# A change to a kernel

A Trainium2 kernel in raw Bass. Each change is traced through the code before it is run; then its result is given, and at the end why.

## The inputs

From the reference program:

~~~python
kernel_name = 'mk_vit_tower_cls_d1_tok_img1024_r4_01a92c'
~~~

The reference program's inputs, by name, type and shape:

~~~text
x: float32 [16, 96, 96, 3]
cls_tok: float32 [1, 1, 256]
L0_tok_W_proj: float32 [256, 768]
L0_tok_b_proj: float32 [256]
L0_tok_pos_emb: float32 [36, 256]
L0_attn_Wq: float32 [256, 256]
L0_attn_Wk: float32 [256, 256]
L0_attn_Wv: float32 [256, 256]
L0_attn_Wo: float32 [256, 256]
L0_attn_bo: float32 [256]
L0_attn_betas: float32 [1, 4, 1, 1]
L0_attn_mem: float32 [4, 64, 64]
L0_attn_z: float32 [4, 64, 1]
L0_ffn_ln_gamma: float32 [256]
L0_ffn_ln_beta: float32 [256]
L0_ffn_router_w: float32 [8, 256]
L0_ffn_w12: float32 [8, 2048, 256]
L0_ffn_w3: float32 [8, 256, 1024]
~~~

## The kernel

This version passes the check below. Parts that the changes do not touch are left out, as marked.

~~~python
from contextlib import ExitStack
import numpy as np
import concourse.bass as bass
from concourse import mybir
F32 = mybir.dt.float32
F32R = mybir.dt.float32r
BF16 = mybir.dt.bfloat16
U32 = mybir.dt.uint32
ALU = mybir.AluOpType
ACT = mybir.ActivationFunctionType
AX_X = mybir.AxisListType.X
P = 128
D = 256
KD = D // P
IMAGES, SIDE, PATCH, CHANNELS = 16, 96, 16, 3
NPATCH = (SIDE // PATCH) ** 2
S = NPATCH + 1
T = IMAGES * S
KE = PATCH * PATCH * CHANNELS // P
IMG_PER_GROUP = P // S
G_ROWS = IMG_PER_GROUP * S
GROUPS = -(-T // G_ROWS)
ROWS = [min(G_ROWS, T - g * G_ROWS) for g in range(GROUPS)]
HEADS, HD = 4, 64
HALF = T // 2
EXPERTS, TOPK = 8, 2
F = 1024
FC = F // P
CAP = -(-T * TOPK * 5 // (4 * EXPERTS))
CW = 192
TAIL = CW - P
PAIRS = EXPERTS // 2
EPS = 1e-5
W12_PARTS = 4
W12_PART = KD * 2 * F // W12_PARTS
FAR = 4096.0
MASKED = -3.0e38
def vit_tower(nc, xT, wpT, pos_cls, bias_rows, wqkvoT, bo, betas, mem_diag, z4, gamma, beta, routerT, w12T, w3T,
              c_mask, c_before, c_ident, c_slots, c_token, c_dup, c_head, out):
    with ExitStack() as ctx:
        def sb(name, shape, dt=F32):
            return ctx.enter_context(nc.sbuf_tensor(name, shape, dt))
        def sem(name):
            return ctx.enter_context(nc.semaphore(name))
        bank = [ctx.enter_context(nc.psum_tensor(f"bank{i}", [P, 512], F32)) for i in range(8)]
        slot_iota = sb("slot_iota", [G_ROWS, CW])
        expert_iota = sb("expert_iota", [G_ROWS, EXPERTS])
        token_plus1 = sb("token_plus1", [G_ROWS, GROUPS])
        dup_far = sb("dup_far", [P, 2])
        h2 = sb("h2", [P, GROUPS, D])
        xn_hi = sb("xn_hi", [G_ROWS, GROUPS, D], F32R)
        xn_lo = sb("xn_lo", [G_ROWS, GROUPS, D], F32R)
        logits = sb("logits", [G_ROWS, GROUPS, EXPERTS])
        top = sb("top", [G_ROWS, GROUPS, 8])
        top_i = sb("top_i", [G_ROWS, GROUPS, 8], U32)
        top_f = sb("top_f", [G_ROWS, GROUPS, 8])
        hot0 = sb("hot0", [G_ROWS, GROUPS, EXPERTS])
        hot1 = sb("hot1", [G_ROWS, GROUPS, EXPERTS])
# ... lines 59 to 65 left out
        wt1 = sb("wt1", [G_ROWS, EXPERTS, GROUPS])
        info = sb("info", [G_ROWS, EXPERTS, GROUPS, 4], F32R)
        w12 = [sb(f"w12_{b}", [P, KD * 2 * F]) for b in range(2)]
        w3 = [sb(f"w3_{b}", [P, FC * D]) for b in range(2)]
        def split_buffers(b):
            return [sb(f"{n}_{b}", [P, size], F32R) for n, size in
                    (("w12_hi", KD * 2 * F), ("w12_lo", KD * 2 * F), ("w3_hi", FC * D), ("w3_lo", FC * D))]
        w_split = [split_buffers(0)]
        dense = ExitStack()
        def sb1(name, shape, dt=F32):
            return dense.enter_context(nc.sbuf_tensor(name, shape, dt))
# ... lines 77 to 80 left out
        mask_bf = sb1("mask_bf", [G_ROWS, G_ROWS], BF16)
        mask = sb1("mask", [G_ROWS, G_ROWS])
        before = sb1("before", [G_ROWS, G_ROWS])
        ones = sb1("ones", [G_ROWS, G_ROWS])
        x_flat = sb1("x_flat", [P, GROUPS * KE * G_ROWS])
        x_sb = x_flat[:, :].rearrange("p (g k c) -> p g k c", g=GROUPS, k=KE)
        x_taken = [0]
        def in_x_space(rows, a, b, c):
            start = x_taken[0]
            x_taken[0] += a * b * c
            return x_flat[0:rows, start:start + a * b * c].rearrange("p (a b c) -> p a b c", a=a, b=b)
        wp_sb = sb1("wp_sb", [P, KE, D])
        w_sb = sb1("w_sb", [P, 4, KD, D])
# ... lines 94 to 134 left out
        pick = sb("pick", [G_ROWS, GROUPS, CW], F32R)
        xb = sb("xb", [P, KD, 2, CW], F32R)
        hi_lo = sb("hi_lo", [P, 2, CW])
        gate_sum = sb("gate_sum", [P, 2, CW])
        up_sum = sb("up_sum", [P, 4, CW])
        sg = sb("sg", [P, 2, CW])
        hid = sb("hid", [P, 4, CW])
        hid_hi = [sb(f"hid_hi{b}", [P, FC, CW], F32R) for b in range(2)]
        hid_lo = [sb(f"hid_lo{b}", [P, FC, CW], F32R) for b in range(2)]
        slot_raw = [sb(f"slot_raw{b}", [P, 2, 4]) for b in range(2)]
        slot_row = sb("slot_row", [P, 2])
        slot_far = sb("slot_far", [P, 2])
        w_slot = [sb(f"w_slot{b}", [P, 2]) for b in range(2)]
        slot_token = [sb(f"slot_token{b}", [P, 2], U32) for b in range(2)]
        yw = [h2[:, n, :] for n in range(4)]
        in_embed = sem("in_embed")
        in_x = [sem(f"in_x{g}") for g in range(GROUPS)]
        in_ident = sem("in_ident")
        in_pos = sem("in_pos")
        pos_done = sem("pos_done")
        in_attn = sem("in_attn")
        in_ffn = sem("in_ffn")
        consts_set = sem("consts_set")
        embed_done = sem("embed_done")
# ... lines 159 to 208 left out
        info_done = sem("info_done")
        dve_step = sem("dve_step")
        w12_in = [sem(f"w12_in{b}") for b in range(2)]
        w3_in = [sem(f"w3_in{b}") for b in range(2)]
        pick_done = sem("pick_done")
        gather_done = sem("gather_done")
        xb_done = sem("xb_done")
        slots_in_psum = sem("slots_in_psum")
        slots_taken = sem("slots_taken")
        slots_stage = sem("slots_stage")
        slots_done = sem("slots_done")
        gu_done = sem("gu_done")
        hi_lo_out = sem("hi_lo_out")
        silu_done = sem("silu_done")
        w12_hi_done = sem("w12_hi_done")
        w12_lo_done = [sem(f"w12_lo_done_{who}") for who in ("dve", "pool")]
        w3_hi_done = sem("w3_hi_done")
        w3_lo_done = sem("w3_lo_done")
        hid_hi_done = sem("hid_hi_done")
# ... lines 228 to 234 left out
        def cols(g):
            return slice(g * G_ROWS, g * G_ROWS + ROWS[g])
        WIDE = [(m, n) for m in range(2) for n in range(2)]
        def half(n):
            return slice(n * HALF, (n + 1) * HALF)
        S_BANK = ((0, 1), (2, 3))
        PT_BANK = 4
        PV_BANK, WO_BANK = 5, 6
        ROUTER_BANK = 7
        PLACE_BANK = 3
        block = ctx.enter_context(nc.Block())
        @block.sync
        def _(sp):
            for n in range(4):
                sp.sem_inc(summed[n], 1)
                sp.sem_inc(yw_free[n], 1)
            for s in range(2):
                sp.sem_inc(yw_done[s], 1)
            sp.sem_inc(hid_lo_done, 4)
            for g in range(GROUPS):
                sp.dma_start(x_sb[:, g, :, :], xT[g]).then_inc(in_x[g], 16)
                if g == 0:
                    sp.dma_start(pos[:, :], pos_cls).then_inc(in_pos, 16)
                    sp.dma_start(bias[:, :], bias_rows).then_inc(in_pos, 16)
            sp.dma_start(mask[:, :], c_mask).then_inc(in_attn, 16)
            sp.dma_start(bo_b[:, :], bo.partition_broadcast(G_ROWS)).then_inc(in_attn, 16)
            sp.dma_start(gate[:, :], betas.partition_broadcast(G_ROWS)).then_inc(in_attn, 16)
            sp.dma_start(z_sb[:, :, :], z4).then_inc(in_attn, 16)
            sp.dma_start(mem_bd[:, :, :], mem_diag).then_inc(in_attn, 16)
            sp.dma_start(head_rows[:, :, :], c_head).then_inc(in_attn, 16)
            for b in range(2):
                sp.dma_start(w12[b][:, :], w12T[b]).then_inc(w12_in[b], 16)
                sp.dma_start(w3[b][:, :], w3T[b]).then_inc(w3_in[b], 16)
                if b == 0:
                    sp.dma_start(gamma_b[:, :], gamma.partition_broadcast(G_ROWS)).then_inc(in_ffn, 16)
                    sp.dma_start(beta_b[:, :], beta.partition_broadcast(G_ROWS)).then_inc(in_ffn, 16)
                    sp.dma_start(router_sb[:, :, :], routerT).then_inc(in_ffn, 16)
                    sp.dma_start(before[:, :], c_before).then_inc(in_ffn, 16)
                    sp.dma_start(slot_iota[:, :], c_slots.partition_broadcast(G_ROWS)).then_inc(in_ffn, 16)
                    sp.dma_start(expert_iota[:, :], c_slots[0:EXPERTS].partition_broadcast(G_ROWS)).then_inc(in_ffn, 16)
                    sp.dma_start(token_plus1[:, :], c_token).then_inc(in_ffn, 16)
                    sp.dma_start(dup_far[:, :], c_dup).then_inc(in_ffn, 16)
            for g in range(GROUPS):
                sp.wait_ge(h2_done, g + 1)
                sp.dma_start(out[g * G_ROWS:g * G_ROWS + ROWS[g], :], h2[0:ROWS[g], g, :]).then_inc(h2_stored, 16)
            with sp.Fori(1, PAIRS) as i:
                for b in range(2):
                    sp.wait_ge(w12_lo_done[0], 4 * i + 2 * (b + 1) - 4)
                    sp.wait_ge(w12_lo_done[1], 4 * i + 2 * (b + 1) - 4)
                    sp.dma_start(w12[b][:, :], w12T[bass.ds(2 * i + b, 1)].rearrange("o p n -> (o p) n")).then_inc(w12_in[b], 16)
                    sp.wait_ge(w3_lo_done, 2 * i + b + 1 - 2)
                    sp.dma_start(w3[b][:, :], w3T[bass.ds(2 * i + b, 1)].rearrange("o p n -> (o p) n")).then_inc(w3_in[b], 16)
            for n in range(4):
                sp.wait_ge(scattered[n], 16 * PAIRS)
            sp.wait_ge(h2_stored, 16 * GROUPS)
        @block.tensor
        def _(pe):
            E_BANK, T_BANK, V_BANK = (0, 1), (2, 3), (4, 5)
            def embed(g):
                R = ROWS[g]
# ... lines 295 to 303 left out
            def turn_hn(g):
                R = ROWS[g]
# ... lines 306 to 313 left out
            def value(g):
                R = ROWS[g]
# ... lines 316 to 331 left out
            QK_BANK = (0, 1, 6, 7)
# ... lines 333 to 341 left out
            def memory_den():
                pe.wait_ge(v_done, GROUPS)
                for g in range(GROUPS):
                    R = ROWS[g]
                    for m in range(2):
                        if g == 0 or cols(g - 1).stop <= HALF < cols(g).stop:
                            pe.wait_ge(sq_done, (1 if g == 0 else 2) + 2 * m)
                        mm = pe.matmul(bank[4][0:R, g * HEADS:(g + 1) * HEADS], sqT[:, m, cols(g)], z_sb[:, m, :],
                                       start=(m == 0), stop=(m == 1))
                mm.then_inc(den_in_psum, 1)
            def memory_turn():
                pe.wait_ge(den_done, 1)
                for g in range(GROUPS):
                    R = ROWS[g]
                    b, c = g // (GROUPS // 2), g % (GROUPS // 2) * G_ROWS
                    tr = pe.transpose(bank[4 + b][0:2 * HEADS, c:c + R],
                                      den_split[0:R, g, :, :].bitcast(F32).rearrange("p s h -> p (s h)"), ident[0:R, 0:R])
                tr.then_inc(denT_in_psum, 1)
# ... lines 360 to 369 left out
            def score(g):
                R = ROWS[g]
                if g >= 2:
                    pe.wait_ge(exp_done, g - 1)
                for hh in range(2):
                    pe.matmul(bank[S_BANK[g % 2][hh]][0:R, 0:2 * R].rearrange("p (h c) -> p h c", h=2), ident_bf[:, 0:R],
                              mask_bf[:, 0:R].unsqueeze(1).broadcast_to([G_ROWS, 2, R]), start=True, stop=False, skip_group_check=True)
                for hd in range(HEADS):
                    rows = slice(HD * (hd % 2), HD * (hd % 2) + HD)
# ... lines 379 to 381 left out
            def turn_probs(g):
                R = ROWS[g]
# ... lines 384 to 391 left out
            def attend(g):
                R = ROWS[g]
# ... lines 394 to 401 left out
            def project(g):
                R = ROWS[g]
                pe.wait_ge(ao_done, g + 1)
                if g >= 1:
                    pe.wait_ge(h2_done, g)
                for k in range(2):
                    mm = pe.matmul(bank[WO_BANK][0:R, 0:D], aoT[:, g % 2, k, 0:R], w_sb[:, 3, k, :],
                                   start=(k == 0), stop=(k == 1))
                mm.then_inc(wo_done, 1)
            def turn_xn(g):
                R = ROWS[g]
                pe.wait_ge(xn_done, g + 1)
                if g >= 1:
                    pe.wait_ge(logits_read, g)
                for k in range(KD):
                    tr = pe.transpose(bank[ROUTER_BANK][:, k * P:k * P + R], xn[0:R, g, k * P:(k + 1) * P], ident[0:R, 0:R])
                tr.then_inc(xnT_in_psum, 1)
            def route(g):
                R = ROWS[g]
                pe.wait_ge(xnT_done, g + 1)
                for k in range(KD):
                    mm = pe.matmul(bank[ROUTER_BANK][0:R, 2 * P:2 * P + EXPERTS], xnT[:, g % 2, k, 0:R],
                                   router_sb[:, k, :], start=(k == 0), stop=(k == KD - 1))
                mm.then_inc(logits_in_psum, 1)
# ... lines 426 to 437 left out
            for g in range(GROUPS - 1):
                later = GROUPS - 1 - g
                pe.matmul(bank[PLACE_BANK][0:G_ROWS, (g + 1) * EXPERTS:GROUPS * EXPERTS].rearrange("p (g e) -> p g e", e=EXPERTS),
                          ones[:, :], hot[:, g:g + 1, :].broadcast_to([G_ROWS, later, EXPERTS]),
                          start=(g == 0), stop=False, skip_group_check=True)
            pe.wait_ge(hot_done, 2)
            mm = pe.matmul(bank[PLACE_BANK][0:G_ROWS, 0:GROUPS * EXPERTS], before[:, :],
                           hot[:, :, :].rearrange("p g e -> p (g e)"), start=False, stop=True, skip_group_check=True)
            mm.then_inc(count_done, 1)
            def gather(i, b):
                pe.wait_ge(pick_done, 2 * (2 * i + b) + 1)
                for k in range(KD):
                    for part, x in enumerate((xn_hi, xn_lo)):
                        for g in range(GROUPS):
                            if k == 0 and part == 0 and g == GROUPS // 2:
                                pe.wait_ge(pick_done, 2 * (2 * i + b) + 2)
                            R = ROWS[g]
                            mm = pe.matmul(bank[4 + k][:, part * CW:(part + 1) * CW], x[0:R, g, k * P:(k + 1) * P],
                                           pick[0:R, g, :], start=(g == 0), stop=(g == GROUPS - 1))
                    mm.then_inc(gather_done, 1)
            def slot_info(i, b):
                for s in range(2):
                    o = bank[5][:, 2 * CW + 4 * s:2 * CW + 4 * s + 4]
                    for g in range(GROUPS):
                        R = ROWS[g]
                        mm = pe.matmul(o, pick[0:R, g, s * TAIL:s * TAIL + P],
                                       info[0:R, bass.ds(2 * i + b, 1), g, :].rearrange("p o c -> p (o c)"),
                                       start=(g == 0), stop=(g == GROUPS - 1))
                mm.then_inc(slots_in_psum, 1)
            def weights_ready(i, b):
                pe.wait_ge(w12_hi_done, W12_PARTS * (2 * i + b + 1))
                for n in range(2):
                    pe.wait_ge(w12_lo_done[n], W12_PARTS // 2 * (2 * i + b + 1))
            def gate_up(i, b, fc):
                hi, lo = (w.rearrange("p (k f) -> p k f", k=KD) for w in (w_split[b][0][:, :], w_split[b][1][:, :]))
                for part in range(2):
                    n = 2 * (fc % 2) + part
                    pe.wait_ge(summed[n], 4 * (2 * i + b) + fc // 2 + 1)
                    ws = slice(part * F + fc * P, part * F + (fc + 1) * P)
                    both, o = bank[n][:, 0:2 * CW], bank[n][:, 0:CW]
                    for k in range(KD):
                        tokens = xb[:, k, :, :].rearrange("p s c -> p (s c)")
                        if k < KD - 1:
                            pe.matmul(both, hi[:, k, ws], tokens, start=(k == 0), stop=False, skip_group_check=True)
                            pe.matmul(o, lo[:, k, ws], xb[:, k, 0, :], start=False, stop=False, skip_group_check=True)
                        else:
                            pe.matmul(o, lo[:, k, ws], xb[:, k, 0, :], start=False, stop=False, skip_group_check=True)
                            mm = pe.matmul(both, hi[:, k, ws], tokens, start=False, stop=True, skip_group_check=True)
                    mm.then_inc(gu_done, 1)
            def down(e, b, fc):
                hi, lo = (w.rearrange("p (f d) -> p f d", f=FC) for w in (w_split[b][2][:, :], w_split[b][3][:, :]))
                if fc == 0:
                    pe.wait_ge(w3_hi_done, e + 1)
                    pe.wait_ge(w3_lo_done, e + 1)
                    for s in range(2):
                        pe.wait_ge(yw_done[s], e + 1)
                pe.wait_ge(hid_hi_done, FC * e + fc + 1)
                pe.wait_ge(hid_lo_done, 4 + FC * e + fc + 1)
                for s in range(2):
                    o = bank[6 + s][:, 0:D]
                    slots = slice(s * TAIL, s * TAIL + P)
                    pe.matmul(o, hid_hi[b][:, fc, slots], hi[:, fc, :], start=(fc == 0), stop=False)
                    pe.matmul(o, hid_hi[b][:, fc, slots], lo[:, fc, :], start=False, stop=False)
                    mm = pe.matmul(o, hid_lo[b][:, fc, slots], hi[:, fc, :], start=False, stop=(fc == FC - 1))
                    if fc == FC - 1:
                        mm.then_inc(y_done, 1)
            def expert(i, b, first=False, last=False):
                pe.wait_ge(xb_done, 2 * (2 * i + b) + 2)
                slot_info(i, b)
                weights_ready(i, b)
                for fc in range(FC):
                    gate_up(i, b, fc)
                    if not first and fc % 2 == 1:
                        down(2 * i + b - 1, 1 - b, fc // 2)
                if not last:
                    gather(i + b, 1 - b)
                if not first:
                    for fc in range(FC // 2, FC):
                        down(2 * i + b - 1, 1 - b, fc)
            pe.wait_ge(xn_hi_done, GROUPS)
            pe.wait_ge(xn_lo_done, GROUPS)
            gather(0, 0)
            pe.wait_ge(info_done, 1)
            expert(0, 0, first=True)
            with pe.Fori(0, PAIRS - 1) as i:
                expert(i, 1)
                expert(i + 1, 0)
            expert(PAIRS - 1, 1, last=True)
            for fc in range(FC):
                down(EXPERTS - 1, 1, fc)
        @block.scalar
        def _(act):
            act.dma_start(wp_sb[:, :, :], wpT).then_inc(in_embed, 16)
            act.dma_start(ident[:, :], c_ident).then_inc(in_ident, 16)
            act.dma_start(w_sb[:, :, :, :], wqkvoT).then_inc(in_attn, 16)
            def copy_hnT(g):
                R = ROWS[g]
                act.wait_ge(hnT_in_psum, g + 1)
                act.activation(hnT[:, :, cols(g)], bank[2 + g % 2][:, 0:2 * P].rearrange("p (k c) -> p k c", k=KD)[:, :, 0:R],
                               ACT.Copy).then_inc(hnT_done, 1)
            def copy_v(g):
                R = ROWS[g]
                act.wait_ge(v_in_psum, g + 1)
                act.activation(v_sb[0:R, g, :], bank[4 + g % 2][0:R, 0:D], ACT.Copy).then_inc(v_done, 1)
# ... lines 542 to 548 left out
            QK_BANK = (0, 1, 6, 7)
# ... lines 550 to 557 left out
            def split_w12(i, b, parts):
                for n in parts:
                    if n == 0:
                        act.wait_ge(w12_in[b], 16 * i + 16)
                    piece = slice(n * W12_PART, (n + 1) * W12_PART)
                    act.activation(w_split[b][0][:, piece], w12[b][:, piece], ACT.Copy).then_inc(w12_hi_done, 1)
            def softmax(t):
                R = ROWS[t]
                act.wait_ge(max_done, t + 1)
                if t >= 2:
                    act.wait_ge(pT_in_psum, t - 1)
                for hd in range(HEADS):
                    a = act.activation(probs[0:R, t % 2, hd, 0:R], bank[S_BANK[t % 2][hd % 2]][0:R, (hd // 2) * R:(hd // 2 + 1) * R], ACT.Exp,
                                       bias=negmax[0:R, t, hd:hd + 1], accum_out=psums[0:R, t, hd:hd + 1])
                a.then_inc(exp_done, 1)
            def copy_probsT(g):
                R = ROWS[g]
                act.wait_ge(pT_in_psum, g + 1)
                if g >= 2:
                    act.wait_ge(pv_done, g - 1)
                act.activation(probsT[0:R, g % 2, :, 0:R], bank[PT_BANK][0:R, 0:HEADS * R].rearrange("p (h c) -> p h c", h=HEADS),
                               ACT.Copy).then_inc(pT_done, 1)
            def split_xn(g):
                R = ROWS[g]
                act.wait_ge(xn_done, g + 1)
                act.activation(xn_hi[0:R, g, :], xn[0:R, g, :], ACT.Copy).then_inc(xn_hi_done, 1)
            def copy_xnT(g):
                R = ROWS[g]
                act.wait_ge(xnT_in_psum, g + 1)
                if g >= 2:
                    act.wait_ge(logits_in_psum, g - 1)
                act.activation(xnT[:, g % 2, :, 0:R], bank[ROUTER_BANK][:, 0:2 * P].rearrange("p (k c) -> p k c", k=KD)[:, :, 0:R],
                               ACT.Copy).then_inc(xnT_done, 1)
            split_w12(0, 0, (0, 1))
            softmax(0)
            act.wait_ge(denT_in_psum, 1)
            first = GROUPS // 2 * G_ROWS
            act.activation(denT[:, 0:first], bank[4][0:2 * HEADS, 0:first], ACT.Copy).then_inc(denT_done, 1)
            act.activation(denT[:, first:T], bank[5][0:2 * HEADS, 0:T - first], ACT.Copy).then_inc(denT_done, 1)
            for n in range(len(WIDE)):
                act.wait_ge(mem_in_psum, n + 1)
# ... lines 599 to 610 left out
            def take_tokens(i, b):
                for k in range(KD):
                    act.wait_ge(gather_done, 2 * (2 * i + b) + k + 1)
                    act.activation(xb[:, k, :, :], bank[4 + k][:, 0:2 * CW].rearrange("p (b c) -> p b c", b=2),
                                   ACT.Copy).then_inc(xb_done, 1)
            def outputs(i, b):
                act.wait_ge(slots_done, 2 * i + b + 1)
                for s in range(2):
                    act.wait_ge(y_done, 2 * (2 * i + b) + s + 1)
                    act.wait_ge(yw_free[2 * b + s], i + 1)
                    act.activation(yw[2 * b + s], bank[6 + s][:, 0:D], ACT.Copy,
                                   scale=w_slot[b][:, s:s + 1]).then_inc(yw_done[s], 1)
            def expert(i, b, first=False, last=False):
                for fc in range(FC + 3):
                    if fc < FC:
                        for part in range(2):
                            n = 2 * (fc % 2) + part
                            act.wait_ge(gu_done, 2 * FC * (2 * i + b) + 2 * fc + part + 1)
                            act.wait_ge(summed[2 * ((fc - 1) % 2) + part], 4 * (2 * i + b) + (fc - 1) // 2 + 2)
                            act.activation(hi_lo[:, part, :], bank[n][:, CW:2 * CW], ACT.Copy).then_inc(hi_lo_out, 1)
                    if fc >= 3:
                        n = fc - 3
                        act.wait_ge(hid_done, FC * (2 * i + b) + n + 1)
                        act.activation(hid_hi[b][:, n, :], hid[:, n % 4, :], ACT.Copy).then_inc(hid_hi_done, 1)
                    if 1 <= fc <= FC:
                        n = fc - 1
                        act.wait_ge(summed[2 * (n % 2)], 4 * (2 * i + b) + n // 2 + 2)
                        act.activation(sg[:, n % 2, :], gate_sum[:, n % 2, :], ACT.Silu).then_inc(silu_done, 1)
                    if not last and fc in W12_STEPS:
                        split_w12(i + b, 1 - b, (W12_STEPS.index(fc),))
                    if not last and fc == FC:
                        take_tokens(i + b, 1 - b)
                if not first:
                    outputs(i + b - 1, 1 - b)
# ... lines 645 to 653 left out
        def _(dve):
            steps = [0]
            def then(ins):
                steps[0] += 1
                ins.then_inc(dve_step, 1)
                dve.wait_ge(dve_step, steps[0])
# ... lines 660 to 669 left out
            def norm1(g):
                R = ROWS[g]
                dve.wait_ge(rstd1_done, g + 1)
                dve.tensor_scalar(hn[0:R, g, :], h[0:R, g, :], mv1[0:R, g, 0:1], rstd1[0:R, g:g + 1],
                                  ALU.subtract, ALU.mult).then_inc(hn_done, 1)
            for g in range(GROUPS):
                R = ROWS[g]
                dve.wait_ge(embed_done, g + 1)
                if g == 0:
                    dve.wait_ge(pos_done, 1)
                dve.tensor_tensor(h[0:R, g, :], bank[g % 2][0:R, 0:D], pos[0:R, :], ALU.add).then_inc(h_copied, 1)
                dve.wait_ge(h_copied, g + 1)
                then(dve.bn_stats(stats[0:R, g, :], h[0:R, g, :]))
                then(dve.bn_aggr(mv1[0:R, g, :], stats[0:R, g, :]))
                dve.tensor_scalar(var1[0:R, g:g + 1], mv1[0:R, g, 1:2], EPS, None, ALU.add).then_inc(var1_done, 1)
                norm1(g)
            dve.wait_ge(in_attn, 112)
            dve.tensor_copy(head_rows_r[:, :, :], head_rows[:, :, :])
            dve.tensor_copy(mask_bf[:, :], mask[:, :]).then_inc(mask_set, 1)
            dve.wait_ge(gate_exp, 1)
            then(dve.tensor_scalar(gate[:, :], gate[:, :], 1.0, None, ALU.add))
            then(dve.reciprocal(gate[:, :], gate[:, :]))
            then(dve.tensor_scalar(keep[:, :], gate[:, :], -1.0, 1.0, ALU.mult, ALU.add))
            for n, (m, hf) in enumerate(WIDE):
                dve.wait_ge(q_done, n + 1)
                dve.tensor_scalar(qneg[:, m, half(hf)], qT[:, m, half(hf)], 0.0, None, ALU.min).then_inc(qneg_done, 1)
            for n, (m, hf) in enumerate(WIDE):
                dve.wait_ge(qexp_done, n + 1)
                dve.scalar_tensor_tensor(out=sqT[:, m, half(hf)], in0=qT[:, m, half(hf)], scalar=0.0,
                                         in1=qneg[:, m, half(hf)], op0=ALU.max, op1=ALU.add).then_inc(sq_done, 1)
            def row_max(g):
                R = ROWS[g]
                dve.wait_ge(s_in_psum, g + 1)
                for hh in range(2):
                    max_ins = dve.tensor_reduce(negmax[0:R, g, hh::2], bank[S_BANK[g % 2][hh]][0:R, 0:2 * R].rearrange("p (h c) -> p h c", h=2),
                                                AX_X, ALU.max)
                then(max_ins)
                dve.tensor_scalar(negmax[0:R, g, :], negmax[0:R, g, :], -1.0, None, ALU.mult).then_inc(max_done, 1)
            def memory_den():
                dve.wait_ge(den_in_psum, 1)
# ... lines 710 to 713 left out
                then(dve.reciprocal(den2, den2))
                then(dve.tensor_tensor(den[:, :, :], den[:, :, :], gate[:, :].unsqueeze(1).broadcast_to([G_ROWS, GROUPS, HEADS]), ALU.mult))
                then(dve.tensor_copy(den_split[:, :, 0, :], den[:, :, :]))
                dve.tensor_tensor(den_split[:, :, 1, :], den[:, :, :], den_split[:, :, 0, :].bitcast(F32),
                                  ALU.subtract).then_inc(den_done, 1)
            def memory_part(n, m, hf):
                dve.wait_ge(memgate_done, n + 1)
                dve.tensor_tensor(memT[:, m, half(hf)], bank[6 + n % 2][:, 0:HALF], memgate[:, n % 2, :], ALU.mult).then_inc(mem_done, 1)
            def normalise(g):
                R = ROWS[g]
                dve.wait_ge(exp_done, g + 1)
                then(dve.reciprocal(psums[0:R, g, :], psums[0:R, g, :]))
                then(dve.tensor_tensor(psums[0:R, g, :], psums[0:R, g, :], keep[0:R, :], ALU.mult))
                dve.tensor_tensor(probs[0:R, g % 2, :, 0:R], probs[0:R, g % 2, :, 0:R],
                                  psums[0:R, g, :].unsqueeze(2).broadcast_to([R, HEADS, R]), ALU.mult).then_inc(pn_done, 1)
            def add_memory(g):
                R = ROWS[g]
                dve.wait_ge(pv_done, g + 1)
                if g == 0:
                    dve.wait_ge(mem_done, 4)
                if g >= 2:
                    dve.wait_ge(wo_done, g - 1)
                dve.tensor_tensor(aoT[:, g % 2, :, 0:R], bank[PV_BANK][:, 0:2 * R].rearrange("p (m c) -> p m c", m=2),
                                  memT[:, :, cols(g)], ALU.add).then_inc(ao_done, 1)
            def residual(g):
                R = ROWS[g]
                dve.wait_ge(wo_done, g + 1)
                dve.wait_ge(h_bo_done, g + 1)
                dve.tensor_tensor(h2[0:R, g, :], bank[WO_BANK][0:R, 0:D], h[0:R, g, :], ALU.add).then_inc(h2_done, 1)
                dve.wait_ge(h2_done, g + 1)
                then(dve.bn_stats(stats[0:R, g, :], h2[0:R, g, :]))
                then(dve.bn_aggr(mv2[0:R, g, :], stats[0:R, g, :]))
                dve.tensor_scalar(var2[0:R, g:g + 1], mv2[0:R, g, 1:2], 1.0 + EPS, EPS * EPS, ALU.mult, ALU.add).then_inc(var2_done, 1)
            def norm2(g):
                R = ROWS[g]
                if g == 0:
                    dve.wait_ge(in_ffn, 128)
                then(dve.scalar_tensor_tensor(out=xg[0:R, g, :], in0=h2[0:R, g, :], scalar=mv2[0:R, g, 0:1],
                                              in1=gamma_b[0:R, :], op0=ALU.subtract, op1=ALU.mult))
                dve.wait_ge(rstd2_done, g + 1)
                dve.scalar_tensor_tensor(out=xn[0:R, g, :], in0=xg[0:R, g, :], scalar=rstd2[0:R, g:g + 1],
                                         in1=beta_b[0:R, :], op0=ALU.mult, op1=ALU.add).then_inc(xn_done, 1)
            def rank(g):
                R = ROWS[g]
                dve.wait_ge(logits_in_psum, g + 1)
                dve.tensor_scalar(logits[0:R, g, :], bank[ROUTER_BANK][0:R, 2 * P:2 * P + EXPERTS], 1e4, -1e4,
                                  ALU.min, ALU.max).then_inc(logits_read, 1)
                dve.wait_ge(logits_read, g + 1)
                then(dve.max(top[0:R, g, :], logits[0:R, g, :]))
                then(dve.max_index(top_i[0:R, g, :], top[0:R, g, :], logits[0:R, g, :]))
            def choices(g0, g1):
                R, gs = ROWS[g0], slice(g0, g1)
                then(dve.tensor_copy(top_f[:, gs, :], top_i[:, gs, :]))
                hots = expert_iota[:, :].unsqueeze(1).broadcast_to([G_ROWS, g1 - g0, EXPERTS])
                dve.tensor_tensor(hot0[:, gs, :], hots, top_f[:, gs, 0:1].broadcast_to([G_ROWS, g1 - g0, EXPERTS]), ALU.is_equal)
                then(dve.tensor_tensor(hot1[:, gs, :], hots, top_f[:, gs, 1:2].broadcast_to([G_ROWS, g1 - g0, EXPERTS]), ALU.is_equal))
                dve.tensor_tensor(hot[0:R, gs, :], hot0[0:R, gs, :], hot1[0:R, gs, :], ALU.add).then_inc(hot_done, 1)
            def split_w12(i, b):
                for n in range(W12_PARTS // 2, W12_PARTS):
                    dve.wait_ge(w12_hi_done, W12_PARTS * (2 * i + b) + n + 1)
                    piece = slice(n * W12_PART, (n + 1) * W12_PART)
                    yield dve.tensor_tensor(w_split[b][1][:, piece], w12[b][:, piece], w_split[b][0][:, piece].bitcast(F32),
                                            ALU.subtract).then_inc(w12_lo_done[0], 1)
            def split_w3(i, b):
                dve.wait_ge(w3_in[b], 16 * i + 16)
                dve.tensor_copy(w_split[b][2][:, :], w3[b][:, :]).then_inc(w3_hi_done, 1)
            def choose(i, b, halves=(0, 1)):
                for part in halves:
                    gs = (slice(0, GROUPS // 2), slice(GROUPS // 2, GROUPS))[part]
                    n = gs.stop - gs.start
                    dve.tensor_tensor(pick[:, gs, :], slot_iota[:, :].unsqueeze(1).broadcast_to([G_ROWS, n, CW]),
                                      place[:, bass.ds(2 * i + b, 1), gs].rearrange("p o g -> p (o g)").unsqueeze(2).broadcast_to([G_ROWS, n, CW]),
                                      ALU.is_equal).then_inc(pick_done, 1)
            memory_den()
            row_max(0)
# ... lines 789 to 803 left out
            then(dve.scalar_tensor_tensor(out=place_gp, in0=bank[PLACE_BANK][0:G_ROWS, 0:GROUPS * EXPERTS].rearrange("p (g e) -> p g e", e=EXPERTS),
                                          scalar=1.0, in1=hot[:, :, :], op0=ALU.add, op1=ALU.mult))
            dve.tensor_scalar(place[:, :, :], place[:, :, :], -1.0, None, ALU.add).then_inc(place_done, 1)
            dve.wait_ge(place_done, 1)
            dve.wait_ge(xn_lo_done, GROUPS)
            choose(0, 0)
            dve.tensor_tensor(gap[:, :], top[:, :, 1], top[:, :, 0], ALU.subtract).then_inc(gap_done, 1)
            dve.wait_ge(e1_done, 1)
            then(dve.tensor_scalar(p0[:, :], e1[:, :], 1.0, 1e-12, ALU.add, ALU.add))
            then(dve.reciprocal(p0[:, :], p0[:, :]))
            then(dve.tensor_tensor(p1[:, :], p0[:, :], e1[:, :], ALU.mult))
            wt_gp = wt[:, :, :].rearrange("p e g -> p g e")
            wt1_gp = wt1[:, :, :].rearrange("p e g -> p g e")
            dve.tensor_tensor(wt_gp, hot0[:, :, :], p0[:, :].unsqueeze(2).broadcast_to([G_ROWS, GROUPS, EXPERTS]), ALU.mult)
            then(dve.tensor_tensor(wt1_gp, hot1[:, :, :], p1[:, :].unsqueeze(2).broadcast_to([G_ROWS, GROUPS, EXPERTS]), ALU.mult))
            then(dve.tensor_tensor(wt[:, :, :], wt[:, :, :], wt1[:, :, :], ALU.add))
            dve.tensor_copy(info[:, :, :, 0], token_plus1[:, :].unsqueeze(1).broadcast_to([G_ROWS, EXPERTS, GROUPS]))
            then(dve.tensor_copy(info[:, :, :, 1], wt[:, :, :]))
            dve.tensor_tensor(info[:, :, :, 2], wt[:, :, :], info[:, :, :, 1].bitcast(F32), ALU.subtract).then_inc(info_done, 1)
            def take_slots(i, b):
                dve.wait_ge(slots_in_psum, 2 * i + b + 1)
                dve.tensor_copy(slot_raw[b][:, :, :], bank[5][:, 2 * CW:2 * CW + 8].rearrange("p (n c) -> p n c", c=4)).then_inc(slots_taken, 1)
            def slots(i, b):
                step = 3 * (2 * i + b)
                dve.wait_ge(yw_free[2 * b + 1], i + 1)
                dve.wait_ge(slots_taken, 2 * i + b + 1)
                dve.tensor_tensor(w_slot[b][:, :], slot_raw[b][:, :, 1], slot_raw[b][:, :, 2], ALU.add)
                dve.tensor_scalar(slot_far[:, :], slot_raw[b][:, :, 0], 0.0, FAR, ALU.is_equal, ALU.mult).then_inc(slots_stage, 1)
                dve.wait_ge(slots_stage, step + 1)
                dve.scalar_tensor_tensor(out=slot_row[:, :], in0=slot_raw[b][:, :, 0], scalar=-1.0, in1=slot_far[:, :],
                                         op0=ALU.add, op1=ALU.add).then_inc(slots_stage, 1)
                dve.wait_ge(slots_stage, step + 2)
                dve.tensor_tensor(slot_row[:, :], slot_row[:, :], dup_far[:, :], ALU.add).then_inc(slots_stage, 1)
                dve.wait_ge(slots_stage, step + 3)
                dve.tensor_copy(slot_token[b][:, :], slot_row[:, :]).then_inc(slots_done, 1)
            def expert(i, b, first=False, last=False):
                pieces = None if last else split_w12(i + b, 1 - b)
                for fc in range(FC + 4):
                    if 2 <= fc <= FC + 1:
                        n = fc - 2
                        dve.wait_ge(hid_lo_done, FC * (2 * i + b) + n + 1)
                        dve.wait_ge(silu_done, FC * (2 * i + b) + n + 1)
                        dve.wait_ge(summed[2 * (n % 2) + 1], 4 * (2 * i + b) + n // 2 + 2)
                        dve.tensor_tensor(hid[:, n % 4, :], sg[:, n % 2, :], up_sum[:, n % 4, :], ALU.mult).then_inc(hid_done, 1)
                    if fc >= 4:
                        n = fc - 4
                        dve.wait_ge(hid_hi_done, FC * (2 * i + b) + n + 1)
                        dve.tensor_tensor(hid_lo[b][:, n, :], hid[:, n % 4, :], hid_hi[b][:, n, :].bitcast(F32),
                                          ALU.subtract).then_inc(hid_lo_done, 1)
                    if fc < FC:
                        for part, total in enumerate((gate_sum[:, fc % 2, :], up_sum[:, fc % 4, :])):
                            n = 2 * (fc % 2) + part
                            dve.wait_ge(hi_lo_out, 2 * FC * (2 * i + b) + 2 * fc + part + 1)
                            dve.tensor_tensor(total, bank[n][:, 0:CW], hi_lo[:, part, :], ALU.add).then_inc(summed[n], 1)
                    if fc == 1:
                        if not first:
                            dve.wait_ge(yw_done[1], 2 * i + b)
                        split_w3(i, b)
                    if fc == 0:
                        take_slots(i, b)
                    if fc == 4 and not first:
                        slots(i + b - 1, 1 - b)
                    if not last:
                        if fc in (2, 3):
                            choose(i + b, 1 - b, (fc - 2,))
                        if fc in (FC, FC + 2):
                            next(pieces)
            expert(0, 0, first=True)
            with dve.Fori(0, PAIRS - 1) as i:
                expert(i, 1)
                expert(i + 1, 0)
            expert(PAIRS - 1, 1, last=True)
            slots(PAIRS - 1, 1)
        @block.gpsimd
        def _(pool):
            pool.wait_ge(in_pos, 32)
            pool.tensor_tensor(pos[:, :], pos[:, :], bias[:, :], ALU.add).then_inc(pos_done, 1)
            pool.wait_ge(consts_set, 1)
            for g in range(GROUPS):
                R = ROWS[g]
                pool.wait_ge(var1_done, g + 1)
                pool.tensor_tensor(rstd1[0:R, g:g + 1], var1[0:R, g:g + 1], minus_half[0:R, :], ALU.pow).then_inc(rstd1_done, 1)
            pool.wait_ge(in_attn, 112)
            for g in range(GROUPS):
                R = ROWS[g]
                pool.wait_ge(hn_done, g + 1)
                pool.tensor_tensor(h[0:R, g, :], h[0:R, g, :], bo_b[0:R, :], ALU.add).then_inc(h_bo_done, 1)
            def split_w12(e, n):
                pool.wait_ge(w12_hi_done, W12_PARTS * e + n + 1)
                piece = slice(n * W12_PART, (n + 1) * W12_PART)
                pool.tensor_tensor(w_split[e % 2][1][:, piece], w12[e % 2][:, piece], w_split[e % 2][0][:, piece].bitcast(F32),
                                   ALU.subtract).then_inc(w12_lo_done[1], 1)
            def split_w3(e):
                pool.wait_ge(w3_hi_done, e + 1)
                pool.tensor_tensor(w_split[e % 2][3][:, :], w3[e % 2][:, :], w_split[e % 2][2][:, :].bitcast(F32),
                                   ALU.subtract).then_inc(w3_lo_done, 1)
            def split_xn(g):
                R = ROWS[g]
                pool.wait_ge(xn_hi_done, g + 1)
                pool.tensor_tensor(xn_lo[0:R, g, :], xn[0:R, g, :], xn_hi[0:R, g, :].bitcast(F32), ALU.subtract).then_inc(xn_lo_done, 1)
            for n in range(W12_PARTS // 2):
                split_w12(0, n)
            for t in range(GROUPS + 1):
                if t < GROUPS:
                    R = ROWS[t]
                    pool.wait_ge(var2_done, t + 1)
                    pool.tensor_tensor(rstd2[0:R, t:t + 1], var2[0:R, t:t + 1], minus_half[0:R, :], ALU.pow).then_inc(rstd2_done, 1)
                if t >= 1:
                    split_xn(t - 1)
            def scatter(e, s):
                n = 2 * (e % 2) + s
                pool.wait_ge(yw_done[s], e + 2)
                pool.indirect_dma_start(out=out, out_offset=bass.IndirectOffsetOnAxis(ap=slot_token[e % 2][:, s:s + 1], axis=0),
                                        in_=yw[n], in_offset=None, bounds_check=T - 1, oob_is_err=False,
                                        compute_op=ALU.add).then_inc(scattered[n], 16)
            def scatter_end(e, s):
                n = 2 * (e % 2) + s
                pool.wait_ge(scattered[n], 16 * (e // 2) + 16)
                pool.sem_inc(yw_free[n], 1)
            pool.wait_ge(h2_stored, 16 * GROUPS)
            for e in range(EXPERTS + 2):
                if e >= 2:
                    scatter(e - 2, 0)
                if e + 1 < EXPERTS:
                    for n in range(W12_PARTS // 2):
                        split_w12(e + 1, n)
                if e >= 2:
                    scatter_end(e - 2, 0)
                    scatter(e - 2, 1)
                if e < EXPERTS:
                    split_w3(e)
                if e >= 2:
                    scatter_end(e - 2, 1)
def _constants():
    q = np.arange(G_ROWS)
    seen = (q[:, None] // S == q[None, :] // S) & (q[:, None] >= q[None, :])
    mask = np.where(seen, 0, MASKED).astype(np.float32)
    before = (q[:, None] < q[None, :]).astype(np.float32)
    slots = np.arange(CW, dtype=np.float32)
    slots[CAP:] = -2 - np.arange(CW - CAP)
    token = np.minimum(q[:, None] + G_ROWS * np.arange(GROUPS)[None, :] + 1, T).astype(np.float32)
    dup = np.zeros((P, 2), np.float32)
    dup[:P - TAIL, 1] = FAR
    head = np.zeros((2, HEADS, 2, P), np.float32)
    for n in range(HEADS):
        head[:, n, n // 2, n % 2 * HD:(n % 2 + 1) * HD] = 1
    return [mask, before, np.eye(P, dtype=np.float32), slots, token, dup, head.reshape(2 * HEADS, 2, P)]
def kernel(x, cls_tok, L0_tok_W_proj, L0_tok_b_proj, L0_tok_pos_emb, L0_attn_Wq, L0_attn_Wk, L0_attn_Wv, L0_attn_Wo,
           L0_attn_bo, L0_attn_betas, L0_attn_mem, L0_attn_z, L0_ffn_ln_gamma, L0_ffn_ln_beta, L0_ffn_router_w,
           L0_ffn_w12, L0_ffn_w3):
    import concourse.bacc as bacc
    from concourse.bass_utils import run_bass_kernel_spmd
    side = SIDE // PATCH
    def to_partitions(a, k):
        return a.reshape(k, P, -1).transpose(1, 0, 2)
    patches = np.asarray(x).reshape(IMAGES, side, PATCH, side, PATCH, CHANNELS).transpose(0, 1, 3, 2, 4, 5).reshape(IMAGES, NPATCH, -1)
    tokens = np.pad(patches, ((0, 0), (1, 0), (0, 0))).reshape(T, -1)
    tokens = np.pad(tokens, ((0, GROUPS * G_ROWS - T), (0, 0))).reshape(GROUPS, G_ROWS, KE, P)
    image_rows = np.concatenate([np.asarray(cls_tok)[0], np.asarray(L0_tok_pos_emb)])
    bias_rows = np.zeros_like(image_rows)
    bias_rows[1:] = np.asarray(L0_tok_b_proj)
    mem, z = np.asarray(L0_attn_mem), np.asarray(L0_attn_z)
    mem_diag = np.zeros((P, 2, P), mem.dtype)
    z4 = np.zeros((P, 2, HEADS), z.dtype)
    for n in range(HEADS):
        rows = slice(n % 2 * HD, (n % 2 + 1) * HD)
        mem_diag[rows, n // 2, rows] = mem[n]
        z4[rows, n // 2, n] = z[n, :, 0]
    weights = [np.asarray(w).T for w in (L0_attn_Wq, L0_attn_Wk, L0_attn_Wv, L0_attn_Wo)]
    arrays = [
        tokens.transpose(0, 3, 2, 1),
        to_partitions(np.asarray(L0_tok_W_proj).T, KE),
        np.tile(image_rows, (IMG_PER_GROUP, 1)),
        np.tile(bias_rows, (IMG_PER_GROUP, 1)),
        np.stack([to_partitions(w, KD) for w in weights], axis=1),
        np.asarray(L0_attn_bo), np.asarray(L0_attn_betas).reshape(HEADS), mem_diag, z4,
        np.asarray(L0_ffn_ln_gamma), np.asarray(L0_ffn_ln_beta),
        to_partitions(np.asarray(L0_ffn_router_w).T, KD),
        np.asarray(L0_ffn_w12).transpose(0, 2, 1).reshape(EXPERTS, KD, P, 2 * F).transpose(0, 2, 1, 3).reshape(EXPERTS, P, -1),
        np.asarray(L0_ffn_w3).transpose(0, 2, 1).reshape(EXPERTS, FC, P, D).transpose(0, 2, 1, 3).reshape(EXPERTS, P, -1),
    ] + _constants()
    nc = bacc.Bacc("TRN2", target_bir_lowering=False, num_devices=1)
    inputs, args = {}, []
    for n, a in enumerate(arrays):
        a = np.ascontiguousarray(a)
        inputs[f"in{n}"] = a
        args.append(nc.dram_tensor(f"in{n}", a.shape, mybir.dt.from_np(a.dtype), kind="ExternalInput").ap())
    args.append(nc.dram_tensor("out", (T, D), F32, kind="ExternalOutput").ap())
    vit_tower(nc, *args)
    r = run_bass_kernel_spmd(nc, [inputs], core_ids=[0])
    return r.results[0]["out"].reshape(IMAGES, S, D)
~~~

## The check

Each version is built for the chip and then run in the instruction-level simulator with its race detector on. The run must end, and the outputs must be finite and agree with the reference within bounds. A version can fail by a data race, a semaphore race, a deadlock, NaN or inf, wrong values, a read of memory that it has not written, or a refusal by the build. The simulator fills memory that was never written with NaN and refuses most reads of bytes that still belong to an earlier tile.

## Change 1, to the kernel above

~~~diff
--- before.py
+++ after.py
@@ -36,7 +36,7 @@
 FAR = 4096.0
 MASKED = -3.0e38
 def vit_tower(nc, xT, wpT, pos_cls, bias_rows, wqkvoT, bo, betas, mem_diag, z4, gamma, beta, routerT, w12T, w3T,
-              c_mask, c_before, c_ident, c_slots, c_token, c_dup, c_head, out):
+              c_mask, c_before, c_ident, c_slots, c_token, c_base, c_head, out):
     with ExitStack() as ctx:
         def sb(name, shape, dt=F32):
             return ctx.enter_context(nc.sbuf_tensor(name, shape, dt))
@@ -45,8 +45,8 @@
         bank = [ctx.enter_context(nc.psum_tensor(f"bank{i}", [P, 512], F32)) for i in range(8)]
         slot_iota = sb("slot_iota", [G_ROWS, CW])
         expert_iota = sb("expert_iota", [G_ROWS, EXPERTS])
-        token_plus1 = sb("token_plus1", [G_ROWS, GROUPS])
-        dup_far = sb("dup_far", [P, 2])
+        token_info = sb("token_info", [G_ROWS, GROUPS])
+        slot_base = sb("slot_base", [P, 2])
         h2 = sb("h2", [P, GROUPS, D])
         xn_hi = sb("xn_hi", [G_ROWS, GROUPS, D], F32R)
         xn_lo = sb("xn_lo", [G_ROWS, GROUPS, D], F32R)
@@ -142,8 +142,6 @@
         hid_hi = [sb(f"hid_hi{b}", [P, FC, CW], F32R) for b in range(2)]
         hid_lo = [sb(f"hid_lo{b}", [P, FC, CW], F32R) for b in range(2)]
         slot_raw = [sb(f"slot_raw{b}", [P, 2, 4]) for b in range(2)]
-        slot_row = sb("slot_row", [P, 2])
-        slot_far = sb("slot_far", [P, 2])
         w_slot = [sb(f"w_slot{b}", [P, 2]) for b in range(2)]
         slot_token = [sb(f"slot_token{b}", [P, 2], U32) for b in range(2)]
         yw = [h2[:, n, :] for n in range(4)]
@@ -215,7 +213,6 @@
         xb_done = sem("xb_done")
         slots_in_psum = sem("slots_in_psum")
         slots_taken = sem("slots_taken")
-        slots_stage = sem("slots_stage")
         slots_done = sem("slots_done")
         gu_done = sem("gu_done")
         hi_lo_out = sem("hi_lo_out")
@@ -272,8 +269,8 @@
                     sp.dma_start(before[:, :], c_before).then_inc(in_ffn, 16)
                     sp.dma_start(slot_iota[:, :], c_slots.partition_broadcast(G_ROWS)).then_inc(in_ffn, 16)
                     sp.dma_start(expert_iota[:, :], c_slots[0:EXPERTS].partition_broadcast(G_ROWS)).then_inc(in_ffn, 16)
-                    sp.dma_start(token_plus1[:, :], c_token).then_inc(in_ffn, 16)
-                    sp.dma_start(dup_far[:, :], c_dup).then_inc(in_ffn, 16)
+                    sp.dma_start(token_info[:, :], c_token).then_inc(in_ffn, 16)
+                    sp.dma_start(slot_base[:, :], c_base).then_inc(in_ffn, 16)
             for g in range(GROUPS):
                 sp.wait_ge(h2_done, g + 1)
                 sp.dma_start(out[g * G_ROWS:g * G_ROWS + ROWS[g], :], h2[0:ROWS[g], g, :]).then_inc(h2_stored, 16)
@@ -484,16 +481,16 @@
                             pe.matmul(o, lo[:, k, ws], xb[:, k, 0, :], start=False, stop=False, skip_group_check=True)
                             mm = pe.matmul(both, hi[:, k, ws], tokens, start=False, stop=True, skip_group_check=True)
                     mm.then_inc(gu_done, 1)
-            def down(e, b, fc):
+            def down(e, b, fc, tiles=(0, 1)):
                 hi, lo = (w.rearrange("p (f d) -> p f d", f=FC) for w in (w_split[b][2][:, :], w_split[b][3][:, :]))
                 if fc == 0:
                     pe.wait_ge(w3_hi_done, e + 1)
                     pe.wait_ge(w3_lo_done, e + 1)
-                    for s in range(2):
+                    for s in tiles:
                         pe.wait_ge(yw_done[s], e + 1)
                 pe.wait_ge(hid_hi_done, FC * e + fc + 1)
                 pe.wait_ge(hid_lo_done, 4 + FC * e + fc + 1)
-                for s in range(2):
+                for s in tiles:
                     o = bank[6 + s][:, 0:D]
                     slots = slice(s * TAIL, s * TAIL + P)
                     pe.matmul(o, hid_hi[b][:, fc, slots], hi[:, fc, :], start=(fc == 0), stop=False)
@@ -503,13 +500,15 @@
                         mm.then_inc(y_done, 1)
             def expert(i, b, first=False, last=False):
                 pe.wait_ge(xb_done, 2 * (2 * i + b) + 2)
-                slot_info(i, b)
                 weights_ready(i, b)
                 for fc in range(FC):
                     gate_up(i, b, fc)
+                    if fc == FC - 3:
+                        slot_info(i, b)
                     if not first and fc % 2 == 1:
                         down(2 * i + b - 1, 1 - b, fc // 2)
                 if not last:
+                    pe.wait_ge(slots_taken, 2 * i + b + 1)
                     gather(i + b, 1 - b)
                 if not first:
                     for fc in range(FC // 2, FC):
@@ -523,8 +522,9 @@
                 expert(i, 1)
                 expert(i + 1, 0)
             expert(PAIRS - 1, 1, last=True)
-            for fc in range(FC):
-                down(EXPERTS - 1, 1, fc)
+            for s in range(2):
+                for fc in range(FC):
+                    down(EXPERTS - 1, 1, fc, (s,))
         @block.scalar
         def _(act):
             act.dma_start(wp_sb[:, :, :], wpT).then_inc(in_embed, 16)
@@ -817,25 +817,17 @@
             dve.tensor_tensor(wt_gp, hot0[:, :, :], p0[:, :].unsqueeze(2).broadcast_to([G_ROWS, GROUPS, EXPERTS]), ALU.mult)
             then(dve.tensor_tensor(wt1_gp, hot1[:, :, :], p1[:, :].unsqueeze(2).broadcast_to([G_ROWS, GROUPS, EXPERTS]), ALU.mult))
             then(dve.tensor_tensor(wt[:, :, :], wt[:, :, :], wt1[:, :, :], ALU.add))
-            dve.tensor_copy(info[:, :, :, 0], token_plus1[:, :].unsqueeze(1).broadcast_to([G_ROWS, EXPERTS, GROUPS]))
+            dve.tensor_copy(info[:, :, :, 0], token_info[:, :].unsqueeze(1).broadcast_to([G_ROWS, EXPERTS, GROUPS]))
             then(dve.tensor_copy(info[:, :, :, 1], wt[:, :, :]))
             dve.tensor_tensor(info[:, :, :, 2], wt[:, :, :], info[:, :, :, 1].bitcast(F32), ALU.subtract).then_inc(info_done, 1)
             def take_slots(i, b):
                 dve.wait_ge(slots_in_psum, 2 * i + b + 1)
                 dve.tensor_copy(slot_raw[b][:, :, :], bank[5][:, 2 * CW:2 * CW + 8].rearrange("p (n c) -> p n c", c=4)).then_inc(slots_taken, 1)
             def slots(i, b):
-                step = 3 * (2 * i + b)
                 dve.wait_ge(yw_free[2 * b + 1], i + 1)
                 dve.wait_ge(slots_taken, 2 * i + b + 1)
                 dve.tensor_tensor(w_slot[b][:, :], slot_raw[b][:, :, 1], slot_raw[b][:, :, 2], ALU.add)
-                dve.tensor_scalar(slot_far[:, :], slot_raw[b][:, :, 0], 0.0, FAR, ALU.is_equal, ALU.mult).then_inc(slots_stage, 1)
-                dve.wait_ge(slots_stage, step + 1)
-                dve.scalar_tensor_tensor(out=slot_row[:, :], in0=slot_raw[b][:, :, 0], scalar=-1.0, in1=slot_far[:, :],
-                                         op0=ALU.add, op1=ALU.add).then_inc(slots_stage, 1)
-                dve.wait_ge(slots_stage, step + 2)
-                dve.tensor_tensor(slot_row[:, :], slot_row[:, :], dup_far[:, :], ALU.add).then_inc(slots_stage, 1)
-                dve.wait_ge(slots_stage, step + 3)
-                dve.tensor_copy(slot_token[b][:, :], slot_row[:, :]).then_inc(slots_done, 1)
+                dve.tensor_tensor(slot_token[b][:, :], slot_raw[b][:, :, 0], slot_base[:, :], ALU.add).then_inc(slots_done, 1)
             def expert(i, b, first=False, last=False):
                 pieces = None if last else split_w12(i + b, 1 - b)
                 for fc in range(FC + 4):
@@ -859,14 +851,14 @@
                         if not first:
                             dve.wait_ge(yw_done[1], 2 * i + b)
                         split_w3(i, b)
-                    if fc == 0:
+                    if fc == FC - 1:
                         take_slots(i, b)
                     if fc == 4 and not first:
                         slots(i + b - 1, 1 - b)
                     if not last:
                         if fc in (2, 3):
                             choose(i + b, 1 - b, (fc - 2,))
-                        if fc in (FC, FC + 2):
+                        if fc in ((5, 7) if first else (FC, FC + 2)):
                             next(pieces)
             expert(0, 0, first=True)
             with dve.Fori(0, PAIRS - 1) as i:
@@ -941,13 +933,13 @@
     before = (q[:, None] < q[None, :]).astype(np.float32)
     slots = np.arange(CW, dtype=np.float32)
     slots[CAP:] = -2 - np.arange(CW - CAP)
-    token = np.minimum(q[:, None] + G_ROWS * np.arange(GROUPS)[None, :] + 1, T).astype(np.float32)
-    dup = np.zeros((P, 2), np.float32)
-    dup[:P - TAIL, 1] = FAR
+    token = (np.minimum(q[:, None] + G_ROWS * np.arange(GROUPS)[None, :], T) - FAR).astype(np.float32)
+    base = np.full((P, 2), FAR, np.float32)
+    base[:P - TAIL, 1] += FAR
     head = np.zeros((2, HEADS, 2, P), np.float32)
     for n in range(HEADS):
         head[:, n, n // 2, n % 2 * HD:(n % 2 + 1) * HD] = 1
-    return [mask, before, np.eye(P, dtype=np.float32), slots, token, dup, head.reshape(2 * HEADS, 2, P)]
+    return [mask, before, np.eye(P, dtype=np.float32), slots, token, base, head.reshape(2 * HEADS, 2, P)]
 def kernel(x, cls_tok, L0_tok_W_proj, L0_tok_b_proj, L0_tok_pos_emb, L0_attn_Wq, L0_attn_Wk, L0_attn_Wv, L0_attn_Wo,
            L0_attn_bo, L0_attn_betas, L0_attn_mem, L0_attn_z, L0_ffn_ln_gamma, L0_ffn_ln_beta, L0_ffn_router_w,
            L0_ffn_w12, L0_ffn_w3):
~~~

### Trace

1. Hunks in order.
   - Signature and SBUF: `token_plus1` becomes `token_info`, `dup_far` becomes `slot_base`. Shapes stay the same.
   - `slot_row`, `slot_far` and semaphore `slots_stage` are removed.
   - The SP loads follow the new names, still on `in_ffn`.
   - PE `down` gains `tiles`. Banks 6 and 7, `yw_done`, `y_done`.
   - PE `expert`: `slot_info` moves from before the gate/up loop to after `gate_up` with fc = 5. It reads `pick` and `info`, and writes bank 5 columns 384..391. A wait on `slots_taken` precedes `gather`.
   - PE tail: the last `down` calls run tile by tile.
   - DVE `slots`: the chain of stages becomes one add into `slot_token`.
   - DVE `expert`: `take_slots` moves from fc 0 to fc 7. In the first expert the w12 pieces move to fc 5 and 7.
   - Host constants: token minus 4096, base 4096 or 8192.

2. Sizes: S = 37, T = 592, G_ROWS = 111, GROUPS = 6, CAP = 185, CW = 192, TAIL = 64, FC = 8. SBUF only shrinks.

3. New names. `token_info` and `slot_base` are each written by one SP load. These replace two loads one for one, so `in_ffn` still reaches 128. DVE waits `in_ffn, 128` in `norm2(0)`, before either is read. Shapes [111, 6] and [128, 2] match the host arrays.

4. Arithmetic. A filled slot sums to token − 4096. Adding 4096 gives the token, and for the duplicates (rows 0..63 of column 1) 8192 gives token + 4096. An empty slot gives 4096 or 8192, past `bounds_check=T - 1`. Can the values survive F32R? The integers lie in −4096..−3504. They need 12 significant bits, where the old ones needed 10. The Trainium skill does not say how many bits F32R keeps, so this stays a small open risk. The add runs in fp32 with a U32 output, and its result is a nonnegative integer.

5. Removed waits. The old chain ordered `slot_far` and `slot_row` reads after writes. The new add reads only `slot_raw[b]`, covered by `dve.wait_ge(slots_taken, 2 * i + b + 1)`, and `slot_base`. Overwriting `slot_token[b]` is guarded by `yw_free[2 * b + 1]`. `w_slot` is written by the DVE instruction just before the one that increments `slots_done`, on a queue that is strict FIFO.

6. PE tail. For s = 0 all 8 chunks run and `y_done` goes from 14 to 15. For s = 1 it goes to 16. ACT waits `2 * (2 * i + b) + s + 1`, that is 15 and 16, in that order. The `yw_done[s], 8` wait is taken per tile before its bank is written. At fc = 0 of s = 1 the w3 waits repeat values already met. This closes.

7. Bank 5. `slot_info(e)` writes columns 384..391 after `gather(e)` has been copied out, since `xb_done` ≥ 2e + 2 is waited first. `take_slots(e)` reads after `slots_in_psum`. `gather(e + 1)` writes bank 5 again only after `pe.wait_ge(slots_taken, 2 * i + b + 1)`. The DVE read therefore cannot meet that write, and ACT does not read bank 5 until `gather_done`. Bank 5 is safe.

8. Cycle check. `take_slots(e)` stands in DVE trip 7, behind the sums of fc 7, which need `gate_up(7)`. `slot_info` was issued on PE after `gate_up(5)`, and PE waits `slots_taken` only after `gate_up(7)`. DVE can reach trip 7 without the next gather, so no cycle arises. For the pieces at fc 5 and 7 of the first expert, ACT must reach the `W12_STEPS` trips for parts 2 and 3. After DVE's trip-5 sums ACT can pass through trip 6, and the values of `W12_STEPS` are left out, so nothing more is claimed.

9. `pick`. The declaration is `pick = sb("pick", [G_ROWS, GROUPS, CW], F32R)`, one buffer for all experts. `choose(e + 1)` writes groups 0..2 in DVE trip 2 and groups 3..5 in trip 3, by `if fc in (2, 3): choose(i + b, 1 - b, (fc - 2,))`. `slot_info(e)` reads `pick[0:R, g, s * TAIL:s * TAIL + P]` for all six groups. Does anything keep the write after the read? Before the change, `take_slots` in DVE trip 0 waited `slots_in_psum`, which comes after all `slot_info` matmuls. That wait preceded trips 2 and 3. Now it sits in trip 7 and no longer does so.

10. Expert 0 by hand. PE runs `gate_up(0..5)`, then `slot_info(0)`. `gate_up(5)` uses n = 2 and 3 and waits `summed[n] >= 5 // 2 + 1 = 3`. The initial 1, DVE trip 1 and DVE trip 3 supply the 3. So `slot_info(0)` cannot start until DVE has done its trip-3 sums. Those come after `choose` part 0 of trip 2, so groups 0..2 of `pick` already hold expert 1's selection. In trip 3 the sums precede `choose` part 1, so the sums' increments let PE go on while that write of groups 3..5 may be pending or running.

11. Is there another order between `choose` part 1 and `slot_info(0)`? `choose` increments `pick_done`, waited on only in `gather`, which PE issues after `gate_up(7)`. `slot_info` has no wait of its own. The DVE waits before that choose are `hi_lo_out`, `silu_done`, `summed` and `hid_lo_done`, tied to chunks up to fc 3 and not to `slot_info`. The write of groups 3..5 and the PE read of the same bytes are therefore unordered in either direction.

12. A middle trip, e = 3 (i = 1, b = 1): `gate_up(5)` waits `summed >= 4·3 + 3 = 15`, again supplied by DVE trip 3. The `down` calls at fc 1 and 3 wait for expert 2's results only. The same gap appears. In expert 7, `last=True` makes no `choose`, so only that trip is clean.

13. Values as well: with groups 0..2 holding e + 1's placement, `info` of expert e is multiplied by the wrong one-hot. Slots then name tokens of the next expert, with weights that are zero or belong to another slot. The scattered rows would be wrong on every schedule.

14. Weighing. The unordered DVE write and PE read of `pick` groups 3..5 occur in the very first expert, while the run is in progress. Wrong values from groups 0..2 are also certain but show only when outputs are compared. The F32R width is a minor doubt beside them. The race detector should stop the run first, on `pick`.

Verdict before the run: it fails with a data race (chance of passing: 3 in 100).

### Result

The version failed with a data race.

~~~text
RaceCondition: Single-core race (core 0)
READ(pick) without proper synchronization with prior op WRITE(pick) which is DVE instruction #195, but this READ is only synchronized with DVE instructions through #194.
Prior Instruction I-2556 : DVE TensorTensor out=[dt.float32r@pick_set+576:[[1152, 111], [1, 576]]] in=[dt.float32@slot_iota_set:[[192, 111], [0, 3], [1, 192]], dt.float32@place_set+9:[[48, 111], [1, 3], [0, 192]]] op=AluOpType.is_equal  update:S[pick_done]++1
Current Instruction I-582 :  PE Matmult out=[dt.float32@bank5_set+384:[[512, 128], [1, 4]]] in=[dt.float32r@info_set+12:[[192, 111], [1, 4]], dt.float32r@pick_set+576:[[1152, 111], [1, 128]]] start_tensor_calc=False stop_tensor_calc=False tile_size=(128, 128) tile_position=(0, 0) 
~~~

## Trying a fix

Steps 9 to 11 found this fault: PE I-582 reads `pick` from offset 576 (group 3) while DVE write I-2556, #195, is `choose` part 1; PE is synchronized only through #194. A repair needs `slot_info` before trip 2's `choose`, and a wait on it.

~~~diff
--- before.py
+++ after.py
@@ -504,5 +504,5 @@
                 for fc in range(FC):
                     gate_up(i, b, fc)
-                    if fc == FC - 3:
+                    if fc == 2:
                         slot_info(i, b)
                     if not first and fc % 2 == 1:
@@ -857,4 +857,6 @@
                         slots(i + b - 1, 1 - b)
                     if not last:
+                        if fc == 2:
+                            dve.wait_ge(slots_in_psum, 2 * i + b + 1)
                         if fc in (2, 3):
                             choose(i + b, 1 - b, (fc - 2,))
~~~

Both writes of `choose` now follow every `slot_info` read. No cycle arises: DVE trip 2's sums already need `gate_up(2)`, and `slot_info` follows it on PE without a wait of its own. `take_slots` stays in trip 7, and `gather` still waits for `slots_taken`. What remains is what the race may have hidden: the F32R width of token minus 4096, and the w12 pieces at fc 5 and 7, which rest on the left-out `W12_STEPS`. Passing is likely. Chance of passing: 88 in 100.

The patched version passed the check.

The run confirms that both halves of `choose` now wait for `slot_info`; the patched version was not run on a chip. The patch cures the fault: the new wait holds back part 0, and part 1 follows it in DVE order. It gives up the place after `gate_up(5)` and lets trip 2's `choose` wait on PE; `take_slots` stays in trip 7. The fix text says that a repair needs `slot_info` before trip 2's `choose`, which is too strict: with `slot_info` left after `gate_up(5)`, both halves of `choose` placed after `take_slots` in trip 7 would also follow its reads (not run). Neither hunk was tested alone. The w12 doubt rested on left-out lines, as the forecast said.

## Why change 1 failed

The deciding rule comes from the code, and the Trainium skill's page "Trainium Architecture — The Big Picture" agrees: engines are ordered only by semaphores. Before the change, the `slots_in_psum` wait of `take_slots` in trip 0 held both halves of `choose` back. A chip would be harmed: groups 0..2 are overwritten before the read on every schedule, so slots get the wrong tokens (not run).

The trace in hindsight. The forecast of a data race was right, and steps 9 to 11 decided it. Side statements in two steps are inexact, and neither bears on the verdict. Step 11's list of DVE waits leaves out `w3_in[b]` in trip 1 and, after the first expert, `yw_done[1]`; neither waits for the same expert's `slot_info`. Step 12 says that the `down` calls wait for expert 2's results only, but their `yw_done[s]` wait of 3 is for the outputs of expert 1. The certain overwrite of steps 10 and 13 is absent from the patched version, where both halves of `choose` come after the `slots_in_psum` wait in trip 2. That version keeps the shifted token values and the one-add `slots`, so its pass settles the F32R doubt of step 4 for the simulator only. Step 8 left the moved w12 pieces open because `W12_STEPS` is left out; the pass shows no deadlock from them. Step 5 rested on FIFO order for `w_slot`, which the pass does not settle for the chip.

To carry over. When a read of a single-buffered operand is moved later together with the wait that confirmed it, find the next write of that buffer and check which remaining wait still holds it back, half by half if the write is split.
